# A change to a kernel

A Trainium2 kernel in raw Bass. Each change is traced through the code before it is run; then its result is given, and at the end why.

## The inputs

From the reference program:

~~~python
kernel_name = 'mk_metaformer_d1_conv_nchw2048_r4_c02cf1'
_drawn_inputs = setup_inputs
def setup_inputs(seed: int=0):
    np.random.seed(seed)
    _w = jnp.asarray
    def _rec_inputs():
        import jax
        import jax.numpy as jnp
        _gk = jax.random.key(seed)
        x = -0.0002221 + 1 * jax.random.normal(jax.random.fold_in(_gk, 1), (16, 512, 24, 8), jnp.float32)
        return x
    x = _rec_inputs()
    def _L0_conv_setup():
        import jax, jax.numpy as jnp
        from jax import lax
        import numpy as np
        B, C, H, W = (16, 512, 24, 8)
        CR = C // 8
        key = jax.random.key(seed)
        k1, k2, k3, k4 = jax.random.split(key, 4)
        x = jax.random.normal(k1, (B, C, H, W), dtype=jnp.float32)
        fc1_w = jax.random.normal(k2, (CR, C), dtype=jnp.float32) * (1.0 / np.sqrt(C))
        fc2_w = jax.random.normal(k3, (C, CR), dtype=jnp.float32) * (1.0 / np.sqrt(CR))
        sa_w = jax.random.normal(k4, (1, 2, 7, 7), dtype=jnp.float32) * 0.1
        return {'x': x, 'fc1_w': fc1_w, 'fc2_w': fc2_w, 'sa_w': sa_w}
    _L0_conv_all = _L0_conv_setup()
    _L0_conv_in = {k: v for k, v in _L0_conv_all.items() if k in ('fc1_w', 'fc2_w', 'sa_w')}
    del _L0_conv_all
    def _L0_ffn_setup():
        import jax, jax.numpy as jnp
        import numpy as np
        EPS = 1e-05
        def _bitlinear(x, w):
            rms = jax.lax.rsqrt(jnp.maximum(jnp.mean(w * w), EPS))
            w_quant = jnp.clip(jnp.round(w * rms), -1.0, 1.0) / rms
            w_quant = jax.lax.stop_gradient(w_quant - w) + w
            scale = 127.0 / jnp.maximum(jnp.max(jnp.abs(x), axis=-1, keepdims=True), EPS)
            x_quant = jnp.clip(jnp.round(x * scale), -128.0, 127.0) / scale
            x_quant = jax.lax.stop_gradient(x_quant - x) + x
            return jnp.einsum('bsd,fd->bsf', x_quant, w_quant)
        key = jax.random.key(seed)
        k1, k2, k3 = jax.random.split(key, 3)
        n_embd, d_ff = (512, 2048)
        B, S = (4, 512)
        x = jax.random.normal(k1, (B, S, n_embd), dtype=jnp.float32)
        w1 = jax.random.normal(k2, (d_ff, n_embd), dtype=jnp.float32) * 0.02
        w2 = jax.random.normal(k3, (n_embd, d_ff), dtype=jnp.float32) * 0.02
        return {'x': x, 'w1': w1, 'w2': w2}
    _L0_ffn_all = _L0_ffn_setup()
    _L0_ffn_in = {k: v for k, v in _L0_ffn_all.items() if k in ('w1', 'w2')}
    del _L0_ffn_all
    return {'x': x, 'L0_conv_fc1_w': _L0_conv_in['fc1_w'], 'L0_conv_fc2_w': _L0_conv_in['fc2_w'], 'L0_conv_sa_w': _L0_conv_in['sa_w'], 'L0_ffn_w1': _L0_ffn_in['w1'], 'L0_ffn_w2': _L0_ffn_in['w2']}
def setup_inputs(seed=0):
    import zlib
    import numpy as np
    out = dict(_drawn_inputs(seed))
    spreads = {}
    factors = {}
    for name, (base, spread) in spreads.items():
        noise = np.random.default_rng([zlib.crc32(name.encode()), seed]).standard_normal(out[name].shape)
        drawn = base * np.exp(spread * noise) if base else spread * noise
        out[name] = jnp.asarray(drawn.astype(out[name].dtype))
    for name, factor in factors.items():
        out[name] = (out[name] * factor).astype(out[name].dtype)
    return out
~~~

## The kernel

This version passes the check below. Parts that the changes do not touch are left out, as marked.

~~~python
import concourse.bass as bass
from concourse import mybir
from contextlib import ExitStack
def metaformer_kernel(nc, x, fc1_w, fc2_w, sa_w, w1, w2, out):
    f32, f16, bf16 = mybir.dt.float32, mybir.dt.float16, mybir.dt.bfloat16
    ALU, ACT, AX = mybir.AluOpType, mybir.ActivationFunctionType, mybir.AxisListType
    B, C, H, W = x.shape
    F = w1.shape[0]
    J = fc1_w.shape[0]
    KS = sa_w.shape[2]
    HALO = KS // 2
    P = 128
    IMG = H * W
    TOK = 2 * IMG
    NT = TOK // P
    NC = C // P
    NF = F // P
    FB = F // 512
    NP = B // 2
    ROWS = P // W
    SPLIT = IMG - P
    EPS = 1e-5
    LN_EPS1, LN_EPS2 = 1e-6, 1e-5
    F16_ZERO = 1536.0
    MAGIC = 1.5 * 2 ** 23 + 0x6600
# ... lines 26 to 28 left out
    with ctx:
        def sb(name, shape, dt=f32):
            return ctx.enter_context(nc.sbuf_tensor(name, shape, dt))
        def pb(name, shape, dt=f32):
            return ctx.enter_context(nc.psum_tensor(name, shape, dt))
        def sem(name):
            return ctx.enter_context(nc.semaphore(name))
# ... lines 36 to 54 left out
        TAPS = KS * W
# ... lines 56 to 65 left out
        xt = [sb(f"xt{i}", [P, NT, C]) for i in range(2)]
        v1 = sb("v1", [P, NT, C])
        pv = [sb(f"pv{i}", [P, NT, C]) for i in range(2)]
        t = [sb(f"t{i}", [P, NT, C]) for i in range(2)]
        cen = [sb(f"cen{i}", [P, C]) for i in range(2)]
        xq = [sb(f"xq{i}", [P, NT, NC, P], f16) for i in range(2)]
        GSTEP = F + 8
# ... lines 73 to 99 left out
        sg = [sb(f"sg{i}", [P, NT]) for i in range(2)]
        st2 = sb("st2", [P, 6])
        mv2 = [sb(f"mv2_{i}", [P, 2]) for i in range(2)]
# ... lines 103 to 106 left out
        rec1 = sb("rec1", [P, 1])
        q1 = [sb(f"q1_{i}", [P, 1]) for i in range(2)]
# ... lines 109 to 125 left out
        ROW_COLS = 3 * 2 * W
        BAND_ROWS = ROWS + 2 * HALO
        PER_BANK = 512 // ROW_COLS
# ... lines 129 to 168 left out
        v1_turned = sem("v1_turned")
        max_ready = sem("max_ready")
        mean_ready = sem("mean_ready")
# ... lines 172 to 183 left out
        conv_done = sem("conv_done")
        sg_tanh_ready = sem("sg_tanh_ready")
        stats2_ready = sem("stats2_ready")
        rs2_ready = sem("rs2_ready")
        q1_ready = sem("q1_ready")
        cen_rounded = sem("cen_rounded")
        xq_turned = sem("xq_turned")
        xq_ready = sem("xq_ready")
        h_done = sem("h_done")
        g_ready = sem("g_ready")
        q2_ready = sem("q2_ready")
        s1_ready = sem("s1_ready")
        s2_ready = sem("s2_ready")
# ... lines 197 to 205 left out
        class Pair:
            def __init__(self, c):
                self.c, self.par = c, c % 2
            def at(self, k, more=0):
                return k * self.c + more
            def half(self, k, more=0):
                return k * (self.c // 2) + more
            def plus(self, d):
                return Pair(self.c + d)
        class Tile:
# ... lines 216 to 219 left out
            def at(self, k=1, more=0):
                return self.pair.at(NT * k, self.s * k + more)
            def turns(self, more=0):
                return 16 * (self.at() // 2 + 1 + more)
        SQUARES_BY_VECTOR = [(2,), (2, 3)]
        BY_VECTOR = [(1, 3), (1, 5)]
        BY_SCALAR = [[n for n in range(8) if n not in BY_VECTOR[k]] for k in range(2)]
        def copied(k, n):
            for semaphore, banks in ((w_copied_v, BY_VECTOR), (w_copied_s, BY_SCALAR)):
                if n in banks[k]:
                    return semaphore, k * len(banks[0]) + banks[k].index(n) + 1
        def wait(eng, semaphore, value):
            if value > 0:
                eng.wait_ge(semaphore, value)
        def weight_block(k, n, m):
            return (m // 2, 2 * n + m % 2) if k == 0 else (n // 2, n % 2 * 8 + m)
        def weight_dst(k, n):
            if k == 0:
                return w1T[:, :, 2 * n * P:(2 * n + 2) * P]
            return w2T[:, n % 2 * 8:(n % 2 + 1) * 8, tile_cols(n // 2)]
        def weight_src(k, n):
            return ps_t[n % 2][:, :].rearrange("p (a b) -> p a b", b=2 * P if k == 0 else P)
        def quarter(k, raw, i):
            return raw[:, 4 * i:4 * i + 4, :] if k == 0 else raw[:, i, :]
        OUT_BANK, V1_BANK, XQ_BANK, X_BANK, CA_BANK = [0, 1, 0], [1, 0, 0, 0], [1, 1, 0], [0, 1, 1], [0, 1, 1]
        def wait_all(eng, pairs):
            for semaphore, value in pairs:
                wait(eng, semaphore, value)
        def low_halves(ap):
            return ap.bitcast(f16).rearrange("p (c two) -> p c two", two=2)[:, :, 0]
        def high_words(ap):
            return ap.bitcast(bf16).rearrange("p (n j two) -> p n j two", j=3, two=2)[:, :, :, 1]
        def tile_cols(s):
            return slice(s * P, (s + 1) * P)
        @block.sync
        def _(sp):
            def load_x(pair):
                wait(sp, x_turned, pair.at(NT, -NT))
                for i in range(2):
                    sp.dma_start(x_in[pair.par][:, :, i * IMG:(i + 1) * IMG],
                                 x_v[pair.at(2, i)]).then_inc(x_loaded[pair.par], 16)
            def store_out(pair):
                for i in range(2):
                    wait(sp, out_ready, pair.at(NT, 2 + i))
                    sp.dma_start(out_v[pair.at(2, i)], out_sb[pair.par][:, :, i * IMG:(i + 1) * IMG]).then_inc(out_stored[pair.par], 16)
            for par in range(2):
                sp.sem_inc(out_stored[par], 32)
            sp.wait_ge(taps_zeroed, 1)
            for wi in range(W):
                first = max(0, wi + HALO - (W - 1))
                last = min(KS - 1, wi + HALO)
                slot = (W - 1) - (wi + HALO - first)
                sp.dma_start(taps_rev[wi:TAPS:W, :, slot:slot + last - first + 1],
                             sa_w[0, :, :, first:last + 1].rearrange("c d k -> d c k")).then_inc(taps_loaded, 16)
            w1_v = w1.rearrange("(k p) c -> p k c", p=P)
            w2_v = w2.rearrange("(k p) f -> p k f", p=P)
            for i in range(4):
                sp.dma_start(w1_raw[:, 4 * i:4 * i + 4, :], w1_v[:, 4 * i:4 * i + 4, :]).then_inc(w1_loaded[i], 16)
            load_x(Pair(1))
            for i in range(4):
                sp.dma_start(w2_raw[:, i, :], w2_v[:, i, :]).then_inc(w2_loaded[i], 16)
            load_x(Pair(2))
            def turn_h(tile):
                wait(sp, o_done, tile.at(1, -1))
                for half in range(2):
                    wait(sp, g16_ready, tile.at(2, half + 1))
                    sp.dma_start_transpose(hq[tile.par][:, half * NF // 2:(half + 1) * NF // 2, :],
                                           g16[tile.par][:, half * F // 2:(half + 1) * F // 2]
                                           ).then_inc(h_turned[tile.par][half], 16)
            turn_h(Tile(Pair(0), 0))
            for c in range(NP):
                turn_h(Tile(Pair(c), 1))
                if c > 0:
                    store_out(Pair(c - 1))
                if c < NP - 3:
                    load_x(Pair(c + 3))
                turn_h(Tile(Pair(c), 2))
                if c < NP - 1:
                    turn_h(Tile(Pair(c + 1), 0))
            store_out(Pair(NP - 1))
            for par in range(2):
                sp.wait_ge(out_stored[par], 32 * NP // 2 + 32)
        @block.gpsimd
        def _(pool):
            made = [0]
            def step(ins):
                made[0] += 1
                ins.then_inc(pool_step, 1)
# ... lines 308 to 333 left out
            def weight_rms(k):
                pool.wait_ge(w_ms_ready, k + 1)
                pool.tensor_tensor(w_rms[:, k:k + 1], w_ms[:, k:k + 1], half_pow[:, 0:1], ALU.pow).then_inc(w_rms_ready, 1)
# ... lines 337 to 342 left out
                def __init__(self, done):
                    self.done = done
                def mark(self, ins):
                    self.done += 1
                    ins.then_inc(pool_step, 1)
                def link(self, ins):
                    self.mark(ins)
                    pool.wait_ge(pool_step, self.done)
            chain = Chain(made[0])
            def rstd(out_ap, tmp, var, eps, n, signal):
                chain.link(pool.tensor_scalar(tmp, var, eps, 1.0, ALU.add, ALU.mult))
                pool.tensor_tensor(out_ap, tmp, half_pow[:, 0:n], ALU.pow).then_inc(signal, 1)
            def normalise1(pair, *tiles):
                cols = slice(tiles[0], tiles[-1] + 1)
                wait(pool, stats1_ready, pair.at(NT, tiles[-1] + 1))
                chain.link(pool.tensor_scalar(ve1[:, cols], mv1[:, cols, 1], LN_EPS1, 1.0, ALU.add, ALU.mult))
                chain.mark(pool.tensor_tensor(rs1[:, cols], ve1[:, cols], half_pow[:, cols], ALU.pow))
                chain.link(pool.tensor_scalar(minus_mean[:, cols], mv1[:, cols, 0], -1.0, 0.0, ALU.mult, ALU.add))
                wait(pool, v1_turned, pair.at(NC))
                wait(pool, scaled, pair.at(NT))
                for s in tiles:
                    pool.tensor_scalar(v1[:, s, :], xt[pair.par][:, s, :], minus_mean[:, s:s + 1], rs1[:, s:s + 1],
                                       ALU.add, ALU.mult).then_inc(normed, 1)
            def rstd2(tile):
                wait(pool, stats2_ready, tile.at(1, 1))
                wait(pool, q1_ready, tile.at(1, -1))
                rstd(rs2[tile.par][:, :], ve2[:, :], mv2[tile.par][:, 1:2], LN_EPS2, 1, rs2_ready)
            def round_x(tile):
                wait(pool, q1_ready, tile.at(1, 1))
                c = cen[tile.par]
                pool.tensor_scalar(c[:, :], c[:, :], q1[tile.par][:, 0:1], MAGIC, ALU.mult, ALU.add).then_inc(cen_rounded, 1)
                if tile.at() == 0:
                    pool.wait_ge(w_unit_ready, 1)
                wait(pool, g_ready, tile.at(FB, FB - NT * FB))
                pool.tensor_scalar(s1[tile.pair.par][:, tile.s:tile.s + 1], lim1[:, :], w_unit[:, 0:1], 1.0,
                                   ALU.mult, ALU.mult).then_inc(s1_ready, 1)
            def round_g(tile, halves=range(2)):
                wait(pool, q2_ready, tile.at(1, 1))
                for half in halves:
                    part = g[tile.par][:, half * F // 2:(half + 1) * F // 2]
                    pool.tensor_scalar(part, part, q2[tile.par][:, 0:1], MAGIC, ALU.mult, ALU.add).then_inc(g_rounded, 1)
                if 1 not in halves:
                    return
                if tile.at() == 0:
                    pool.wait_ge(w_unit_ready, 2)
                wait(pool, res_ready, tile.at(1, -2))
                pool.tensor_scalar(s2[tile.third][:, :], lim127[:, :], w_unit[:, 1:2], 1.0,
                                   ALU.mult, ALU.mult).then_inc(s2_ready, 1)
            normalise1(Pair(0), 0, 1, 2)
            weight_rms(0)
# ... lines 393 to 405 left out
            def body(pair, attend, normalise, turn, split):
                nxt, fresh = pair.plus(1), pair.plus(3)
                if normalise:
                    rstd2(Tile(nxt, 0))
                if split:
                    round_g(Tile(pair, 1), (1,))
                if normalise:
                    round_x(Tile(nxt, 0))
                round_g(Tile(pair, 2))
                if normalise:
                    rstd2(Tile(nxt, 1))
                    round_x(Tile(nxt, 1))
                    round_g(Tile(nxt, 0))
                    rstd2(Tile(nxt, 2))
                    round_x(Tile(nxt, 2))
                if turn:
                    normalise1(fresh, 0, 1)
                    round_g(Tile(nxt, 1), (0,))
                    normalise1(fresh, 2)
                elif normalise:
                    round_g(Tile(nxt, 1))
# ... lines 427 to 429 left out
        def _(act):
# ... lines 431 to 433 left out
            act.dma_start(fc2_raw[:, :, :], fc2_w.rearrange("(k p) j -> p k j", p=P)).then_inc(fc_loaded, 16)
            def copy(out_ap, in_ap, signal, func=ACT.Copy, **more):
                act.activation(out_ap, in_ap, func, **more).then_inc(signal, 1)
            def copy_x(tile, bank):
                wait(act, x_turned, tile.at(1, 1))
                wait(act, q1_ready, tile.at(1, 1 - 2 * NT))
                copy(xt[tile.pair.par][:, tile.s, :], front[bank][:, :], xt_ready)
            def token_mean(pair, k, bank):
                wait(act, max_ready, pair.at(NC, k + 1))
                if k == 0:
                    wait(act, fc1_done, pair.at(1))
                for i in range(2):
                    wait(act, mean_ready, pair.at(2 * NC, 2 * k + i - 1))
                    copy(junk_m[:, i, :], front[bank][:, i * IMG:(i + 1) * IMG], mean_ready, scale=1.0 / IMG,
                         accum_out=pooled[:, k, 2 + i:3 + i])
            def gate_channels(pair):
                wait(act, fc2_done, pair.at(1, 1))
                wait(act, ca_ready, pair.at(1))
                copy(ca_tanh[:, :, :], fc2_ps, ca_tanh_ready, ACT.Tanh, scale=0.5)
            def copy_caT(pair):
                wait(act, ca_turned, pair.at(1, 1))
                wait(act, ca_spread, pair.at(NT))
                if pair.c == 0:
                    act.wait_ge(rest_zeroed, 4)
                copy(caT[0:6, :], caT_ps[0:6, :], caT_ready)
            def sum_channels(tile):
                wait(act, scaled, tile.at(1, 1))
                wait(act, stat_ready, tile.pair.at(1, -1))
                wait(act, summed, tile.at())
                copy(junk_p[:, :], pv[tile.pair.par][:, tile.s, :], summed, scale=1.0 / C,
                     accum_out=ch_stat[tile.pair.par][:, tile.s, 0, 0:1])
            def gate_tokens(pair):
                wait(act, conv_sum_ready, pair.at(1, 1))
                copy(sg_tanh[pair.par][:, :], conv_sum[:, :], sg_tanh_ready, ACT.Tanh, scale=0.5)
            def copy_xq(tile, bank):
                wait(act, xq_turned, tile.at(1, 1))
                wait(act, h_done, tile.at(FB, FB - NT * FB))
                copy(xq[tile.pair.par][:, tile.s, :, :],
                     front16[bank][:, 0:C].rearrange("p (k q) -> p k q", k=NC), xq_ready, bias=-F16_ZERO)
            def gelu(tile, gate=None, banks=h_loop, blocks=range(FB)):
                wait(act, s1_ready, tile.at(1, 1))
                for b in blocks:
                    if b == 0 and gate:
                        gate_tokens(gate)
                    if b == 2:
                        wait(act, g16_ready, tile.at(2, -2))
                    wait(act, h_done, tile.at(FB, b + 1))
                    copy(g[tile.par][:, b * 512:(b + 1) * 512], banks[b], g_ready, ACT.Gelu,
                         scale=s1[tile.pair.par][:, tile.s:tile.s + 1])
            def pack_g(tile, half):
                if tile.at() < 2:
                    act.wait_ge(w_turned, 10)
                cols = slice(half * F // 2, (half + 1) * F // 2)
                wait(act, g_rounded, tile.at(2, half + 1))
                wait(act, h_turned[tile.par][half], tile.turns(-1))
                copy(g16[tile.par][:, cols], low_halves(g[tile.par][:, cols]), g16_ready, bias=-F16_ZERO)
            def copy_out(tile, bank):
                wait(act, res_turned, tile.at(1, 1))
                wait(act, out_stored[tile.pair.par], tile.pair.half(32, 32))
                copy(out_sb[tile.pair.par][:, :, tile_cols(tile.s)],
                     front[bank][:, :].rearrange("p (k q) -> p k q", k=NC), out_ready)
            def squares(k, raw, loaded, turns):
                for turn in turns:
                    i = [i for i in range(4) if i not in SQUARES_BY_VECTOR[k]][turn]
                    act.wait_ge(loaded[i], 16)
                    wait(act, squares_done, 3 * k + turn)
                    dst = junk[:, :].rearrange("p (a b) -> p a b", b=C) if k == 0 else junk[:, :]
                    copy(dst, quarter(k, raw, i), squares_done, ACT.Square, accum_out=w_sq[:, k, i:i + 1])
            def copy_weights(k, banks):
                for n in banks:
                    act.wait_ge(w_turned, 8 * k + n + 1)
                    copy(weight_dst(k, n), weight_src(k, n), w_copied_s, ACT.Tanh, scale=16.0,
                         bias=sharp_bias[:, 0:1])
# ... lines 507 to 523 left out
                copy_x(Tile(pair1, s), (s + 1) % 2)
            act.wait_ge(masks_ready, 2)
            copy_weights(0, (0, 2))
            gate_tokens(pair0)
            copy_weights(0, (4, 5, 6, 7))
            squares(1, w2_raw, w2_loaded, (0,))
            copy_xq(Tile(pair0, 0), 0)
            token_mean(pair1, 0, 1)
            squares(1, w2_raw, w2_loaded, (1,))
            gelu(Tile(pair0, 0), None, h_start, (0, 1))
            token_mean(pair1, 1, 1)
            token_mean(pair1, 2, 0)
            gelu(Tile(pair0, 0), None, h_start, (2, 3))
            copy_weights(1, (0,))
            token_mean(pair1, 3, 1)
            copy_weights(1, (2, 3))
            gate_channels(pair1)
            copy_weights(1, (4,))
            copy_xq(Tile(pair0, 1), 0)
            copy_caT(pair1)
            copy_weights(1, (6, 7))
            sum_channels(Tile(pair1, 0))
            gelu(Tile(pair0, 1), None, h_start, (0,))
            sum_channels(Tile(pair1, 1))
            gelu(Tile(pair0, 1), None, h_start, (1,))
            sum_channels(Tile(pair1, 2))
            gelu(Tile(pair0, 1), None, h_start, (2, 3))
            pack_g(Tile(pair0, 0), 0)
            pack_g(Tile(pair0, 0), 1)
            copy_x(Tile(pair2, 0), 1)
            copy_xq(Tile(pair0, 2), 0)
            copy_x(Tile(pair2, 1), 1)
            copy_x(Tile(pair2, 2), 0)
            def body(pair, attend, normalise, turn):
                nxt, att, fresh = pair.plus(1), pair.plus(2), pair.plus(3)
                gelu(Tile(pair, 2), nxt if normalise else None)
                pack_g(Tile(pair, 1), 0)
                if pair.c > 0:
                    copy_out(Tile(pair.plus(-1), 2), OUT_BANK[0])
                if attend:
                    token_mean(att, 0, V1_BANK[0])
                pack_g(Tile(pair, 1), 1)
                if attend:
                    token_mean(att, 1, V1_BANK[1])
                if normalise:
                    copy_xq(Tile(nxt, 0), XQ_BANK[0])
                if attend:
                    token_mean(att, 2, V1_BANK[2])
                if normalise:
                    gelu(Tile(nxt, 0))
                pack_g(Tile(pair, 2), 0)
                copy_out(Tile(pair, 0), OUT_BANK[1])
                if attend:
                    token_mean(att, 3, V1_BANK[3])
                pack_g(Tile(pair, 2), 1)
                if normalise:
                    copy_xq(Tile(nxt, 1), XQ_BANK[1])
                if attend:
                    gate_channels(att)
                if turn:
                    copy_x(Tile(fresh, 0), X_BANK[0])
                    copy_x(Tile(fresh, 1), X_BANK[1])
                if normalise:
                    gelu(Tile(nxt, 1), blocks=(0, 1))
                if attend:
                    copy_caT(att)
                if normalise:
                    gelu(Tile(nxt, 1), blocks=(2, 3))
                if attend:
                    sum_channels(Tile(att, 0))
                    sum_channels(Tile(att, 1))
                if normalise:
                    pack_g(Tile(nxt, 0), 0)
                copy_out(Tile(pair, 1), OUT_BANK[2])
                if attend:
                    sum_channels(Tile(att, 2))
                if turn:
                    copy_x(Tile(fresh, 2), X_BANK[2])
                if normalise:
                    copy_xq(Tile(nxt, 2), XQ_BANK[2])
                    pack_g(Tile(nxt, 0), 1)
# ... lines 605 to 608 left out
        def _(dve):
            class Chain:
                def __init__(self):
                    self.done = 0
                def link(self, ins):
                    self.done += 1
                    ins.then_inc(vector_step, 1)
                    self.wait()
                def mark(self, ins):
                    self.done += 1
                    ins.then_inc(vector_step, 1)
                def wait(self):
                    dve.wait_ge(vector_step, self.done)
            chain = Chain()
            link = chain.link
            def stats1(pair, *tiles):
                channel_stats(pair, *tiles)
                aggregate(pair, *tiles)
            def channel_stats(pair, *tiles):
                for s in tiles:
                    wait(dve, xt_ready, pair.at(NT, s + 1))
                    chain.mark(dve.bn_stats(st1[:, s, :], xt[pair.par][:, s, :]))
            def aggregate(pair, *tiles):
                chain.wait()
                wait(dve, normed, pair.at(NT))
                for s in tiles:
                    dve.bn_aggr(mv1[:, s, :], st1[:, s, :]).then_inc(stats1_ready, 1)
            def token_max(pair, k, bank):
                wait(dve, v1_turned, pair.at(NC, k + 1))
                if k == 0:
                    wait(dve, fc1_done, pair.at(1))
                dve.tensor_reduce(pooled[:, k, 0:2], front[bank][:, 0:TOK].rearrange("p (i t) -> p i t", i=2),
                                  AX.X, ALU.max).then_inc(max_ready, 1)
            def hidden(pair):
                wait(dve, fc1_done, pair.at(1, 1))
                wait(dve, fc2_done, pair.at(1))
                link(dve.tensor_scalar(hid_r[:, :], fc1_ps, 0.0, None, ALU.max))
                if pair.c == 0:
                    dve.wait_ge(rest_zeroed, 2)
                dve.tensor_tensor(hid[0:J, :], hid_r[:, 0:2], hid_r[:, 2:4], ALU.add).then_inc(hid_ready, 1)
            def split_gate(pair):
                wait(dve, ca_tanh_ready, pair.at(1, 1))
                wait(dve, ca_turned, pair.at(1))
                if pair.c == 0:
                    dve.wait_ge(rest_zeroed, 3)
                parts = ca.rearrange("p k i j -> p (k i) j")
                heads = high_words(ca.rearrange("p k i j -> p (k i j)"))
                link(dve.tensor_scalar(parts[:, :, 0], ca_tanh[:, :, :].rearrange("p k i -> p (k i)"), 0.5, 0.5,
                                       ALU.mult, ALU.add))
                link(dve.tensor_tensor(parts[:, :, 1], parts[:, :, 0], heads[:, :, 0], ALU.subtract))
                dve.tensor_tensor(parts[:, :, 2], parts[:, :, 1], heads[:, :, 1], ALU.subtract).then_inc(ca_ready, 1)
            def scale_channels(tile, bank):
                wait(dve, ca_spread, tile.at(1, 1))
                wait(dve, normed, tile.at(1, 1))
                dve.tensor_tensor_reduce(out=pv[tile.pair.par][:, tile.s, :], in0=v1[:, tile.s, :],
                                         in1=front[bank][:, :], scale=1.0, scalar=-3.0e38, op0=ALU.mult,
                                         op1=ALU.max, accum_out=ch_stat[tile.pair.par][:, tile.s, 1, 0:1]
                                         ).then_inc(scaled, 1)
            def split_stats(pair):
                wait(dve, summed, pair.at(NT, NT))
                wait(dve, scaled, pair.at(NT, NT))
                wait(dve, conv_done, pair.at(1))
                flat = ch_stat[pair.par][:, :, :, :]
                parts = flat.rearrange("p s c j -> p (s c) j")
                heads = high_words(flat.rearrange("p s c j -> p (s c j)"))
                link(dve.tensor_tensor(parts[:, :, 1], parts[:, :, 0], heads[:, :, 0], ALU.subtract))
                dve.tensor_tensor(parts[:, :, 2], parts[:, :, 1], heads[:, :, 1], ALU.subtract).then_inc(stat_ready, 1)
            def sum_conv(pair):
                wait(dve, conv_done, pair.at(1, 1))
                wait(dve, sg_tanh_ready, pair.at(1))
                dve.tensor_reduce(conv_sum[:, :], conv_ps, AX.X, ALU.add).then_inc(conv_sum_ready, 1)
            def token_gate(pair):
                wait(dve, sg_tanh_ready, pair.at(1, 1))
                link(dve.tensor_scalar(sg[pair.par][:, :], sg_tanh[pair.par][:, :], 0.5, 0.5, ALU.mult, ALU.add))
            def add_attention(tile):
                par, s = tile.pair.par, tile.s
                t_tile = t[par][:, s, :]
                wait(dve, scaled, tile.at(1, 1))
                wait(dve, xt_ready, tile.at(1, 1))
                wait(dve, res_ready, tile.at(1, 1 - 2 * NT))
                link(dve.scalar_tensor_tensor(t_tile, pv[par][:, s, :], sg[par][:, s:s + 1],
                                              xt[par][:, s, :], ALU.mult, ALU.add))
                link(dve.bn_stats(st2[:, :], t_tile))
                wait(dve, rs2_ready, tile.at(1, -1))
                dve.bn_aggr(mv2[tile.par][:, :], st2[:, :]).then_inc(stats2_ready, 1)
            def centre(tile):
                par, s = tile.pair.par, tile.s
                t_tile, c = t[par][:, s, :], cen[tile.par]
                wait(dve, stats2_ready, tile.at(1, 1))
                wait(dve, xq_turned, tile.at(1, -1))
                link(dve.tensor_scalar(c[:, :], t_tile, mv2[tile.par][:, 0:1], None, ALU.subtract))
                link(dve.tensor_reduce(amax1[:, :], c[:, :], AX.X, ALU.max, apply_absolute_value=True))
                wait(dve, rs2_ready, tile.at(1, 1))
                r = rs2[tile.par][:, 0:1]
                link(dve.tensor_scalar(lim1[:, :], amax1[:, :], r, EPS, ALU.mult, ALU.max))
                link(dve.reciprocal(rec1[:, :], lim1[:, :]))
                wait(dve, cen_rounded, tile.at(1, -1))
                dve.tensor_scalar(q1[tile.par][:, :], rec1[:, :], r, 127.0, ALU.mult, ALU.mult).then_inc(q1_ready, 1)
            def hidden_max(tile, i):
                wait(dve, g_ready, tile.at(FB, (i + 1) * FB // 2))
                if tile.at() < 2:
                    dve.wait_ge(eps_ready, 2)
                first = tile.par * GSTEP
                chain.mark(dve.tensor_reduce(amax2[:, i:i + 1],
                                             w1_room[:, first + i * F // 2:first + (i + 1) * F // 2 + i], AX.X,
                                             ALU.max, apply_absolute_value=True))
            def hidden_scale(tile):
                chain.wait()
                wait(dve, s2_ready, tile.at())
                link(dve.tensor_scalar(lim127[:, :], amax2[:, 0:1], amax2[:, 1:2], 1.0 / 127.0, ALU.max, ALU.mult))
                wait(dve, g_rounded, tile.at(2, -2))
                dve.reciprocal(q2[tile.par][:, :], lim127[:, :]).then_inc(q2_ready, 1)
            def add_ffn(tile):
                wait(dve, o_done, tile.at(1, 1))
                wait(dve, s2_ready, tile.at(1, 1))
                dve.scalar_tensor_tensor(res[tile.par][:, :], ps_o[:, :], s2[tile.third][:, 0:1],
                                         t[tile.pair.par][:, tile.s, :], ALU.mult, ALU.add).then_inc(res_ready, 1)
            def squares(k, raw, loaded):
                for i in SQUARES_BY_VECTOR[k]:
                    dve.wait_ge(loaded[i], 16)
                    part = quarter(k, raw, i)
                    dst = junk_v[:, :].rearrange("p (a b) -> p a b", b=C) if k == 0 else junk_v[:, :]
                    link(dve.tensor_tensor_reduce(out=dst, in0=part, in1=part, scale=1.0, scalar=0.0, op0=ALU.mult,
                                                  op1=ALU.add, accum_out=w_sq[:, k, i:i + 1]))
            def weight_sum(k):
                dve.wait_ge(squares_done, 3 + 2 * k)
                dve.tensor_reduce(w_sum[:, k:k + 1], w_sq[:, k, :], AX.X, ALU.add).then_inc(w_sum_ready, 1)
            def weight_floor(k):
                dve.wait_ge(ms_ready, k + 1)
                dve.tensor_scalar(w_ms[:, k:k + 1], ms_ps[:, k:k + 1], EPS, None, ALU.max).then_inc(w_ms_ready, 1)
            def round_weights(k, raw):
                dve.wait_ge(w_rms_ready, k + 1)
                for i in (0, 2):
                    part = quarter(k, raw, i)
                    dve.tensor_scalar(part, part, w_rms[:, k:k + 1], MAGIC, ALU.mult, ALU.add).then_inc(w_even_rounded, 1)
                if k == 1:
                    dve.reciprocal(w_unit[:, k:k + 1], w_rms[:, k:k + 1]).then_inc(w_unit_ready, 1)
                    return
                link(dve.reciprocal(w_unit[:, k:k + 1], w_rms[:, k:k + 1]))
                dve.tensor_scalar(w_unit[:, k:k + 1], w_unit[:, k:k + 1], 1.0 / 127.0, None,
                                  ALU.mult).then_inc(w_unit_ready, 1)
            def copy_weights(k, banks):
                for n in banks:
                    dve.wait_ge(w_turned, 8 * k + n + 1)
                    dst = weight_dst(k, n)
                    dve.tensor_scalar(dst, weight_src(k, n), F16_ZERO - 1, F16_ZERO + 1, ALU.max,
                                      ALU.min).then_inc(w_clipped, 1)
                    dve.wait_ge(w_clipped, copied(k, n)[1])
                    dve.tensor_scalar(dst, dst, -F16_ZERO, None, ALU.add).then_inc(w_copied_v, 1)
            def make_taps():
# ... lines 759 to 765 left out
                dve.tensor_tensor(taps_split[:, 2], taps_r1[:, :, :], taps_split[:, 1],
                                  ALU.subtract).then_inc(taps_ready, 1)
            def make_bands():
                dve.wait_ge(band_zeroed, 2)
# ... lines 770 to 797 left out
            copy_weights(0, (1,))
            stats1(pair1, 0, 1, 2)
            sum_conv(pair0)
            copy_weights(0, (3,))
            token_gate(pair0)
            add_attention(Tile(pair0, 0))
            centre(Tile(pair0, 0))
            token_max(pair1, 0, 1)
            squares(1, w2_raw, w2_loaded)
            weight_sum(1)
            token_max(pair1, 1, 1)
            weight_floor(1)
            token_max(pair1, 2, 0)
            round_weights(1, w2_raw)
            add_attention(Tile(pair0, 1))
            dve.wait_ge(w_turned, 8)
            for i in range(2):
                dve.memset(g_eps[i], EPS).then_inc(eps_ready, 1)
            token_max(pair1, 3, 1)
            copy_weights(1, (1,))
            hidden(pair1)
            centre(Tile(pair0, 1))
            split_gate(pair1)
            hidden_max(Tile(pair0, 0), 0)
            copy_weights(1, (5,))
            scale_channels(Tile(pair1, 0), 1)
            hidden_max(Tile(pair0, 0), 1)
            scale_channels(Tile(pair1, 1), 0)
            hidden_scale(Tile(pair0, 0))
            scale_channels(Tile(pair1, 2), 1)
            add_attention(Tile(pair0, 2))
            centre(Tile(pair0, 2))
            hidden_max(Tile(pair0, 1), 0)
            hidden_max(Tile(pair0, 1), 1)
            split_stats(pair1)
            hidden_scale(Tile(pair0, 1))
            channel_stats(pair2, 0, 1, 2)
            sum_conv(pair1)
            aggregate(pair2, 0, 1, 2)
            def body(pair, attend, normalise, turn):
                nxt, att, fresh = pair.plus(1), pair.plus(2), pair.plus(3)
                if pair.c > 0:
                    add_ffn(Tile(pair.plus(-1), 2))
                if normalise:
                    token_gate(nxt)
                    add_attention(Tile(nxt, 0))
                    centre(Tile(nxt, 0))
                if attend:
                    token_max(att, 0, V1_BANK[0])
                hidden_max(Tile(pair, 2), 0)
                if attend:
                    token_max(att, 1, V1_BANK[1])
                hidden_max(Tile(pair, 2), 1)
                hidden_scale(Tile(pair, 2))
                if attend:
                    token_max(att, 2, V1_BANK[2])
                add_ffn(Tile(pair, 0))
                if normalise:
                    add_attention(Tile(nxt, 1))
                    centre(Tile(nxt, 1))
                if attend:
                    token_max(att, 3, V1_BANK[3])
                if normalise:
                    hidden_max(Tile(nxt, 0), 0)
                    hidden_max(Tile(nxt, 0), 1)
                if attend:
                    hidden(att)
                if normalise:
                    hidden_scale(Tile(nxt, 0))
                add_ffn(Tile(pair, 1))
                if normalise:
                    add_attention(Tile(nxt, 2))
                if attend:
                    split_gate(att)
                if normalise:
                    centre(Tile(nxt, 2))
                    hidden_max(Tile(nxt, 1), 0)
                if attend:
                    scale_channels(Tile(att, 0), CA_BANK[0])
                    scale_channels(Tile(att, 1), CA_BANK[1])
                if turn:
                    channel_stats(fresh, 0, 1)
                if attend:
                    scale_channels(Tile(att, 2), CA_BANK[2])
                if turn:
                    aggregate(fresh, 0, 1)
                if normalise:
                    hidden_max(Tile(nxt, 1), 1)
                    hidden_scale(Tile(nxt, 1))
                if attend:
                    split_stats(att)
                if turn:
                    channel_stats(fresh, 2)
                if attend:
                    sum_conv(att)
                if turn:
                    aggregate(fresh, 2)
            for c in range(NP):
                body(Pair(c), c < NP - 2, c < NP - 1, c < NP - 3)
            add_ffn(Tile(Pair(NP - 1), 2))
        @block.tensor
        def _(pe):
            def turn_x(tile, bank, freed):
                wait(pe, x_loaded[tile.pair.par], tile.pair.half(32, 32))
                wait_all(pe, freed)
                for k in range(NC):
                    last = pe.transpose(front[bank][:, tile_cols(k)], x_in[tile.pair.par][:, k, tile_cols(tile.s)],
                                        id32[:, :])
                last.then_inc(x_turned, 1)
                return [(xt_ready, tile.at(1, 1))]
            def turn_v1(pair, k, bank, freed):
                wait(pe, normed, pair.at(NT, NT))
                wait_all(pe, freed)
                for s in range(NT):
                    last = pe.transpose(front[bank][:, tile_cols(s)], v1[:, s, tile_cols(k)], id32[:, :])
                last.then_inc(v1_turned, 1)
                return [(mean_ready, pair.at(2 * NC, 2 * k + 2))]
            def fc1(pair):
                wait(pe, max_ready, pair.at(NC, NC))
                wait(pe, mean_ready, pair.at(2 * NC, 2 * NC))
                wait(pe, conv_sum_ready, pair.at(1))
                for k in range(NC):
                    last = pe.matmul(fc1_ps, fc1T[:, k, :], pooled[:, k, :], start=(k == 0), stop=(k == NC - 1))
                last.then_inc(fc1_done, 1)
# ... lines 922 to 952 left out
            def turn_xq(tile, bank, freed):
                wait(pe, cen_rounded, tile.at(1, 1))
                wait_all(pe, freed)
                q = low_halves(cen[tile.par][:, :])
                for k in range(NC):
                    last = pe.transpose(front16[bank][:, tile_cols(k)], q[:, tile_cols(k)], id16[:, :])
                last.then_inc(xq_turned, 1)
                return [(xq_ready, tile.at(1, 1))]
            def ffn_in(tile, banks=h_loop, blocks=range(FB)):
# ... lines 962 to 1024 left out
            def weights_ready(k):
                pe.wait_ge(*copied(k, BY_VECTOR[k][-1]))
                pe.wait_ge(*copied(k, BY_SCALAR[k][-1]))
# ... lines 1028 to 1085 left out
            def body(pair, attend, normalise, turn):
                nxt, att, fresh = pair.plus(1), pair.plus(2), pair.plus(3)
                a = [(xq_ready, pair.at(NT, NT))]
                b = [(xt_ready, att.at(NT, NT))] if attend else [(scaled, NP * NT), (out_ready, pair.at(NT, -2))]
                if attend:
                    a = a + b
                ffn_in(Tile(pair, 2))
                if pair.c > 0:
                    a = turn_res(Tile(pair.plus(-1), 2), OUT_BANK[0], a)
                if attend:
                    b = turn_v1(att, 0, V1_BANK[0], b)
                ffn_out(Tile(pair, 0), (0, 1))
                if attend:
                    a = turn_v1(att, 1, V1_BANK[1], a)
                ffn_out(Tile(pair, 0), (2,))
                if normalise:
                    b = turn_xq(Tile(nxt, 0), XQ_BANK[0], b)
                ffn_out(Tile(pair, 0), (3,))
                if attend:
                    a = turn_v1(att, 2, V1_BANK[2], a)
                if normalise:
                    ffn_in(Tile(nxt, 0))
                b = turn_res(Tile(pair, 0), OUT_BANK[1], b)
                if attend:
                    a = turn_v1(att, 3, V1_BANK[3], a)
                ffn_out(Tile(pair, 1), (0, 1))
                ffn_out(Tile(pair, 1), (2,))
                if normalise:
                    b = turn_xq(Tile(nxt, 1), XQ_BANK[1], b)
                if attend:
                    fc1(att)
                ffn_out(Tile(pair, 1), (3,))
                if attend:
                    if turn:
                        a = turn_x(Tile(fresh, 0), X_BANK[0], a)
                    fc2(att)
                    if turn:
                        b = turn_x(Tile(fresh, 1), X_BANK[1], b)
                if normalise:
                    ffn_in(Tile(nxt, 1), blocks=(0, 1))
                if attend:
                    turn_ca(att)
                if normalise:
                    ffn_in(Tile(nxt, 1), blocks=(2, 3))
                if attend:
                    a = spread_ca(Tile(att, 0), CA_BANK[0], a)
                    b = spread_ca(Tile(att, 1), CA_BANK[1], b)
                ffn_out(Tile(pair, 2), (0,))
                a = turn_res(Tile(pair, 1), OUT_BANK[2], a)
                if attend:
                    b = spread_ca(Tile(att, 2), CA_BANK[2], b)
                ffn_out(Tile(pair, 2), (1, 2))
                if turn:
                    b = turn_x(Tile(fresh, 2), X_BANK[2], b)
                if normalise:
                    a = turn_xq(Tile(nxt, 2), XQ_BANK[2], a)
                ffn_out(Tile(pair, 2), (3,))
                if attend:
                    conv(att)
# ... lines 1145 to 1147 left out
_INS = ["x", "L0_conv_fc1_w", "L0_conv_fc2_w", "L0_conv_sa_w", "L0_ffn_w1", "L0_ffn_w2"]
def kernel(**inputs):
# ... lines 1150 to 1155 left out
    for name in _INS:
        a = _np.ascontiguousarray(inputs[name])
        arrays[f"in_{name}"] = a
        args.append(nc.dram_tensor(f"in_{name}", a.shape, _mybir.dt.from_np(a.dtype), kind="ExternalInput").ap())
    shape = inputs["x"].shape
    args.append(nc.dram_tensor("out_0", shape, _mybir.dt.float32, kind="ExternalOutput").ap())
# ... lines 1162 to 1165 left out
~~~

## The check

Each version is built for the chip and then run in the instruction-level simulator with its race detector on. The run must end, and the outputs must be finite and agree with the reference within bounds. A version can fail by a data race, a semaphore race, a deadlock, NaN or inf, wrong values, a read of memory that it has not written, or a refusal by the build. The simulator fills memory that was never written with NaN and refuses most reads of bytes that still belong to an earlier tile.

## Change 1, to the kernel above

~~~diff
--- before.py
+++ after.py
@@ -187,6 +187,7 @@
         rs2_ready = sem("rs2_ready")
         q1_ready = sem("q1_ready")
         cen_rounded = sem("cen_rounded")
+        cen_ready = sem("cen_ready")
         xq_turned = sem("xq_turned")
         xq_ready = sem("xq_ready")
         h_done = sem("h_done")
@@ -411,12 +412,12 @@
                     round_g(Tile(pair, 1), (1,))
                 if normalise:
                     round_x(Tile(nxt, 0))
+                    rstd2(Tile(nxt, 1))
                 round_g(Tile(pair, 2))
                 if normalise:
-                    rstd2(Tile(nxt, 1))
                     round_x(Tile(nxt, 1))
+                    rstd2(Tile(nxt, 2))
                     round_g(Tile(nxt, 0))
-                    rstd2(Tile(nxt, 2))
                     round_x(Tile(nxt, 2))
                 if turn:
                     normalise1(fresh, 0, 1)
@@ -439,7 +440,7 @@
                 wait(act, q1_ready, tile.at(1, 1 - 2 * NT))
                 copy(xt[tile.pair.par][:, tile.s, :], front[bank][:, :], xt_ready)
             def token_mean(pair, k, bank):
-                wait(act, max_ready, pair.at(NC, k + 1))
+                wait(act, v1_turned, pair.at(NC, k + 1))
                 if k == 0:
                     wait(act, fc1_done, pair.at(1))
                 for i in range(2):
@@ -465,6 +466,11 @@
             def gate_tokens(pair):
                 wait(act, conv_sum_ready, pair.at(1, 1))
                 copy(sg_tanh[pair.par][:, :], conv_sum[:, :], sg_tanh_ready, ACT.Tanh, scale=0.5)
+            def centre(tile):
+                wait(act, stats2_ready, tile.at(1, 1))
+                wait(act, xq_turned, tile.at(1, -1))
+                copy(cen[tile.par][:, :], t[tile.pair.par][:, tile.s, :], cen_ready, ACT.Identity, scale=-1.0,
+                     bias=mv2[tile.par][:, 0:1])
             def copy_xq(tile, bank):
                 wait(act, xq_turned, tile.at(1, 1))
                 wait(act, h_done, tile.at(FB, FB - NT * FB))
@@ -527,6 +533,7 @@
             gate_tokens(pair0)
             copy_weights(0, (4, 5, 6, 7))
             squares(1, w2_raw, w2_loaded, (0,))
+            centre(Tile(pair0, 0))
             copy_xq(Tile(pair0, 0), 0)
             token_mean(pair1, 0, 1)
             squares(1, w2_raw, w2_loaded, (1,))
@@ -538,6 +545,7 @@
             token_mean(pair1, 3, 1)
             copy_weights(1, (2, 3))
             gate_channels(pair1)
+            centre(Tile(pair0, 1))
             copy_weights(1, (4,))
             copy_xq(Tile(pair0, 1), 0)
             copy_caT(pair1)
@@ -548,6 +556,7 @@
             gelu(Tile(pair0, 1), None, h_start, (1,))
             sum_channels(Tile(pair1, 2))
             gelu(Tile(pair0, 1), None, h_start, (2, 3))
+            centre(Tile(pair0, 2))
             pack_g(Tile(pair0, 0), 0)
             pack_g(Tile(pair0, 0), 1)
             copy_x(Tile(pair2, 0), 1)
@@ -556,7 +565,10 @@
             copy_x(Tile(pair2, 2), 0)
             def body(pair, attend, normalise, turn):
                 nxt, att, fresh = pair.plus(1), pair.plus(2), pair.plus(3)
-                gelu(Tile(pair, 2), nxt if normalise else None)
+                gelu(Tile(pair, 2), nxt if normalise else None, blocks=(0, 1, 2))
+                if normalise:
+                    centre(Tile(nxt, 0))
+                gelu(Tile(pair, 2), blocks=(3,))
                 pack_g(Tile(pair, 1), 0)
                 if pair.c > 0:
                     copy_out(Tile(pair.plus(-1), 2), OUT_BANK[0])
@@ -570,7 +582,9 @@
                 if attend:
                     token_mean(att, 2, V1_BANK[2])
                 if normalise:
-                    gelu(Tile(nxt, 0))
+                    gelu(Tile(nxt, 0), blocks=(0,))
+                    centre(Tile(nxt, 1))
+                    gelu(Tile(nxt, 0), blocks=(1, 2, 3))
                 pack_g(Tile(pair, 2), 0)
                 copy_out(Tile(pair, 0), OUT_BANK[1])
                 if attend:
@@ -584,7 +598,9 @@
                     copy_x(Tile(fresh, 0), X_BANK[0])
                     copy_x(Tile(fresh, 1), X_BANK[1])
                 if normalise:
-                    gelu(Tile(nxt, 1), blocks=(0, 1))
+                    gelu(Tile(nxt, 1), blocks=(0,))
+                    centre(Tile(nxt, 2))
+                    gelu(Tile(nxt, 1), blocks=(1,))
                 if attend:
                     copy_caT(att)
                 if normalise:
@@ -691,19 +707,16 @@
                 link(dve.bn_stats(st2[:, :], t_tile))
                 wait(dve, rs2_ready, tile.at(1, -1))
                 dve.bn_aggr(mv2[tile.par][:, :], st2[:, :]).then_inc(stats2_ready, 1)
-            def centre(tile):
-                par, s = tile.pair.par, tile.s
-                t_tile, c = t[par][:, s, :], cen[tile.par]
-                wait(dve, stats2_ready, tile.at(1, 1))
-                wait(dve, xq_turned, tile.at(1, -1))
-                link(dve.tensor_scalar(c[:, :], t_tile, mv2[tile.par][:, 0:1], None, ALU.subtract))
+            def limit(tile):
+                c = cen[tile.par]
+                wait(dve, cen_ready, tile.at(1, 1))
                 link(dve.tensor_reduce(amax1[:, :], c[:, :], AX.X, ALU.max, apply_absolute_value=True))
                 wait(dve, rs2_ready, tile.at(1, 1))
                 r = rs2[tile.par][:, 0:1]
                 link(dve.tensor_scalar(lim1[:, :], amax1[:, :], r, EPS, ALU.mult, ALU.max))
                 link(dve.reciprocal(rec1[:, :], lim1[:, :]))
                 wait(dve, cen_rounded, tile.at(1, -1))
-                dve.tensor_scalar(q1[tile.par][:, :], rec1[:, :], r, 127.0, ALU.mult, ALU.mult).then_inc(q1_ready, 1)
+                dve.tensor_scalar(q1[tile.par][:, :], rec1[:, :], r, -127.0, ALU.mult, ALU.mult).then_inc(q1_ready, 1)
             def hidden_max(tile, i):
                 wait(dve, g_ready, tile.at(FB, (i + 1) * FB // 2))
                 if tile.at() < 2:
@@ -801,7 +814,7 @@
             copy_weights(0, (3,))
             token_gate(pair0)
             add_attention(Tile(pair0, 0))
-            centre(Tile(pair0, 0))
+            limit(Tile(pair0, 0))
             token_max(pair1, 0, 1)
             squares(1, w2_raw, w2_loaded)
             weight_sum(1)
@@ -816,7 +829,7 @@
             token_max(pair1, 3, 1)
             copy_weights(1, (1,))
             hidden(pair1)
-            centre(Tile(pair0, 1))
+            limit(Tile(pair0, 1))
             split_gate(pair1)
             hidden_max(Tile(pair0, 0), 0)
             copy_weights(1, (5,))
@@ -826,7 +839,7 @@
             hidden_scale(Tile(pair0, 0))
             scale_channels(Tile(pair1, 2), 1)
             add_attention(Tile(pair0, 2))
-            centre(Tile(pair0, 2))
+            limit(Tile(pair0, 2))
             hidden_max(Tile(pair0, 1), 0)
             hidden_max(Tile(pair0, 1), 1)
             split_stats(pair1)
@@ -836,56 +849,56 @@
             aggregate(pair2, 0, 1, 2)
             def body(pair, attend, normalise, turn):
                 nxt, att, fresh = pair.plus(1), pair.plus(2), pair.plus(3)
-                if pair.c > 0:
-                    add_ffn(Tile(pair.plus(-1), 2))
                 if normalise:
                     token_gate(nxt)
                     add_attention(Tile(nxt, 0))
-                    centre(Tile(nxt, 0))
+                hidden_max(Tile(pair, 2), 0)
+                if normalise:
+                    limit(Tile(nxt, 0))
                 if attend:
                     token_max(att, 0, V1_BANK[0])
-                hidden_max(Tile(pair, 2), 0)
                 if attend:
                     token_max(att, 1, V1_BANK[1])
                 hidden_max(Tile(pair, 2), 1)
+                if normalise:
+                    add_attention(Tile(nxt, 1))
                 hidden_scale(Tile(pair, 2))
                 if attend:
                     token_max(att, 2, V1_BANK[2])
                 add_ffn(Tile(pair, 0))
                 if normalise:
-                    add_attention(Tile(nxt, 1))
-                    centre(Tile(nxt, 1))
+                    limit(Tile(nxt, 1))
+                    hidden_max(Tile(nxt, 0), 0)
                 if attend:
                     token_max(att, 3, V1_BANK[3])
                 if normalise:
-                    hidden_max(Tile(nxt, 0), 0)
                     hidden_max(Tile(nxt, 0), 1)
                 if attend:
                     hidden(att)
                 if normalise:
+                    add_attention(Tile(nxt, 2))
                     hidden_scale(Tile(nxt, 0))
                 add_ffn(Tile(pair, 1))
-                if normalise:
-                    add_attention(Tile(nxt, 2))
                 if attend:
                     split_gate(att)
                 if normalise:
-                    centre(Tile(nxt, 2))
-                    hidden_max(Tile(nxt, 1), 0)
+                    limit(Tile(nxt, 2))
                 if attend:
                     scale_channels(Tile(att, 0), CA_BANK[0])
                     scale_channels(Tile(att, 1), CA_BANK[1])
+                if normalise:
+                    hidden_max(Tile(nxt, 1), 0)
+                if attend:
+                    scale_channels(Tile(att, 2), CA_BANK[2])
                 if turn:
                     channel_stats(fresh, 0, 1)
-                if attend:
-                    scale_channels(Tile(att, 2), CA_BANK[2])
-                if turn:
                     aggregate(fresh, 0, 1)
                 if normalise:
                     hidden_max(Tile(nxt, 1), 1)
                     hidden_scale(Tile(nxt, 1))
                 if attend:
                     split_stats(att)
+                add_ffn(Tile(pair, 2))
                 if turn:
                     channel_stats(fresh, 2)
                 if attend:
@@ -894,7 +907,6 @@
                     aggregate(fresh, 2)
             for c in range(NP):
                 body(Pair(c), c < NP - 2, c < NP - 1, c < NP - 3)
-            add_ffn(Tile(Pair(NP - 1), 2))
         @block.tensor
         def _(pe):
             def turn_x(tile, bank, freed):
@@ -911,7 +923,7 @@
                 for s in range(NT):
                     last = pe.transpose(front[bank][:, tile_cols(s)], v1[:, s, tile_cols(k)], id32[:, :])
                 last.then_inc(v1_turned, 1)
-                return [(mean_ready, pair.at(2 * NC, 2 * k + 2))]
+                return [(max_ready, pair.at(NC, k + 1)), (mean_ready, pair.at(2 * NC, 2 * k + 2))]
             def fc1(pair):
                 wait(pe, max_ready, pair.at(NC, NC))
                 wait(pe, mean_ready, pair.at(2 * NC, 2 * NC))
~~~

### Trace

1. The hunks in order.
   - New semaphore `cen_ready`.
   - Pool `body`: `rstd2(Tile(nxt, 1))` moves ahead of `round_g(Tile(pair, 2))`, and `rstd2(Tile(nxt, 2))` ahead of `round_g(Tile(nxt, 0))`. Touches `ve2`, `rs2`, `rs2_ready`.
   - ScalarE `token_mean` waits on `v1_turned` instead of `max_ready`. Touches `front` banks and `pooled`.
   - New ScalarE `centre`: writes `cen`, reads `t` and `mv2`, increments `cen_ready`.
   - Three prologue calls of it; in `body` three calls, with the `gelu` calls split by blocks.
   - VectorE `centre` becomes `limit`: the subtract goes, with its waits on `stats2_ready` and `xq_turned`; `q1` gets factor -127.0.
   - VectorE `body` reordered; `add_ffn(Tile(pair, 2))` moves to the end of its own pair.
   - `turn_v1` returns both `max_ready` and `mean_ready`.

2. Arithmetic of `centre`. ScalarE computes `func(scale * in + bias)`, so with `scale=-1.0` and `bias=mv2[...][:, 0:1]` it stores mean - t, the negative of the old value, in one rounding. `apply_absolute_value=True` leaves `amax1` unchanged. `q1` is rec * r * -127, so `c * q1 + MAGIC` in `round_x` has the old sign. The operands are fp32 SBUF and a [P, 1] bias, which the engine takes. Values agree.

3. Who writes `cen` before `limit` reads it? For tile i, ScalarE increments `cen_ready` on the activation, and `limit` waits for i+1. Pool overwrites after `q1_ready` i+1, which follows the linked reduce. ScalarE's write for i+2 waits `xq_turned` at `tile.at(1, -1)`, that is i+1, so the transpose of tile i has finished. Write, read, rewrite, transpose and next write form one chain.

4. `t` and `mv2` as read by ScalarE. `t` is written under a link before `bn_aggr(...).then_inc(stats2_ready, 1)`, and `centre` waits `stats2_ready` i+1. `bn_aggr` of tile i+2 rewrites `mv2[par]`; could ScalarE still be reading tile i? On VectorE `limit(i)` and `limit(i+1)` come before `add_attention(i+2)`, and `limit(i)` waited for `cen_ready`. The Pool read of `mv2` is covered by `wait(dve, rs2_ready, tile.at(1, -1))`. The removed `stats2_ready` wait also kept `st2` from being rewritten early; `cen_ready` follows `stats2_ready` on ScalarE, so a `limit` between two `add_attention` calls still orders it.

5. Pool reorder. `ve2` is single. Between `rstd2(nxt, 1)` and `rstd2(nxt, 2)` stands `round_x(nxt, 1)`, which waits `q1_ready`, which follows `rs2_ready` of that tile. `lim1` is read by Pool for `s1`; `limit` of the next tile writes it after `rs2_ready` of its own tile, and `round_x(i-1)` still precedes `rstd2(i)`. `rs2[par]` is rewritten after `q1_ready` at i-1, so `limit(i-2)` has read it. These close.

6. Does `rstd2(nxt, 1)` now block `round_g(pair, 2)` in a cycle? It needs `add_attention(nxt, 1)`, behind `limit(nxt, 0)`, `token_max(att, 0)` and `(att, 1)`, and `hidden_max(pair, 2)`. `limit(nxt, 0)` needs ScalarE `centre(nxt, 0)`, after `gelu` blocks 0 to 2 of (pair, 2), whose `g16_ready` wait was met in the previous body. `token_max(att, 1)` needs `turn_v1(att, 1)`, freed by `copy_out(pair-1, 2)`, behind `pack_g(pair, 1)` half 0, rounded in the previous body. None needs `round_g(pair, 2)`. No cycle.

7. `rstd2(nxt, 2)` before `round_g(nxt, 0)`: it needs `add_attention(nxt, 2)`, behind `hidden(att)`, hence `fc1`, hence `turn_xq(nxt, 1)` and `token_mean(att, 3)`. The first needs `round_x(nxt, 1)`, earlier on Pool; the second sits behind `pack_g(pair, 2, 0)`, whose `round_g(pair, 2)` is earlier too. `limit(nxt, 2)` needs ScalarE `centre(nxt, 2)`, placed before `copy_caT`, and `copy_x` before it needs only `turn_x`. `split_gate` precedes `limit(nxt, 2)`, so `turn_ca` is fed. It moves forward.

8. `add_ffn(pair, 2)` at the end of `body`. It waits `o_done` for that tile, behind `turn_xq(nxt, 2)` and `turn_x(fresh, 2)`. Those need `scaled(att, 2)`, `round_x(nxt, 2)` and `copy_out(pair, 1)`, all fed by earlier VectorE work; Pool's `round_g(nxt, 0)` needs `q2_ready` from `hidden_scale(nxt, 0)`, also earlier. `conv(att)` comes after on TensorE, and `sum_conv` after on VectorE. `res[par]` of tile i-2 was read by `turn_res(pair, 0)`, issued before; MATMULs complete in order. At c = NP-1 the tile is finished inside `body`, so the removed tail call is not missed. `res_ready` counts stay in tile order.

9. `amax2`: is a column overwritten before use? `hidden_scale(pair, 2)` links its read before `hidden_max(nxt, 0)`; `hidden_scale(nxt, 0)` before `hidden_max(nxt, 1)`. Each `hidden_scale` starts with `chain.wait()`. Not overwritten.

10. Prologue. ScalarE `centre(pair0, 0)` waits for `add_attention(pair0, 0)`, which needs only `gate_tokens(pair0)`, earlier. `centre(pair0, 1)` follows `copy_weights(1, (2, 3))` and `gate_channels(pair1)`, fed by VectorE `copy_weights(1, (1,))` and `hidden`, both ahead of `limit(pair0, 1)`. `centre(pair0, 2)` follows `gelu(pair0, 1)` and `sum_channels(pair1, 2)`, whose `scaled` is earlier on VectorE. The TensorE and Pool prologue lines are left out, so whether `turn_xq(pair0, 2)` stands behind `ffn_in(pair0, 1)` is not visible; ScalarE's own order, `copy_xq(pair0, 2)` after `gelu(pair0, 1)`, fits that.

11. `token_mean`. ScalarE and VectorE now both start on `v1_turned`, so they may read one `front` bank at once. Bytes: both only read it, and `pooled` columns 0:2 and 2:4 are disjoint. `fc1` waits both counts; for the next pair `k == 0` has `fc1_done` on both engines. Reuse of the bank: `turn_v1` returns `max_ready` k+1 and `mean_ready` 2k+2, and the printed `body` passes those lists to `turn_v1`, `turn_xq` and `turn_x`, which call `wait_all`. So no write meets a reader.

12. Is the read pair itself a fault? The Trainium skill's PSUM page says that two engines on the same bank and quadrant collide on the chip, ScalarE read with VectorE read included. Nothing in the new code orders these two reads: both have v1_turned k+1 and neither waits for the other. The check here is a simulator's race detector, and a data race in memory requires a write. Whether its bank-conflict test counts two reads does not follow from the printed lines. This is the one open exposure, and it would show as B.

13. Forecast. The dependency chains for `cen`, `mv2`, `t`, `lim1` and `res` close, the sign is restored, and the order of the five queues advances in a middle trip and in the last. The riskiest new access is the parallel read of a `front` bank; its reuse is closed by `return [(max_ready, pair.at(NC, k + 1)), (mean_ready, ...)]`. If reads against reads are counted as a conflict, it fails as B; otherwise it is expected to pass.

Verdict before the run: it passes the check (chance of passing: 66 in 100).

### Result

The version failed with a data race.

~~~text
PsumBankConflict: PSUM bank conflict (core 0): Activation READ(front0) and the earlier DVE READ(front0) both use PSUM bank 5, partitions 0-31, and nothing orders them: the earlier instruction is DVE instruction #26 and engine Activation is only synchronized with DVE instructions through #20.
Prior Instruction I-1846 : DVE TensorReduce wait:S[v1_turned]>=1 out=[dt.float32@pooled_set:[[16, 128], [1, 2]]] in=[dt.float32@front0_set:[[512, 128], [192, 2], [1, 192]]] op=AluOpType.max axis=AxisListType.X  update:S[max_ready]++1
Current Instruction I-764 : ACT Activation wait:S[v1_turned]>=1 out=[dt.bfloat16@junk_m_set:[[384, 128], [1, 192]], dt.float32@pooled_set+2:[[16, 128], [1, 1]]] in=[dt.float32@front0_set:[[512, 128], [1, 192]], 0, 0.005208333333333333, 0] func=ActivationFunctionType.Copy  update:S[mean_ready]++1
~~~

## Trying a fix

Step 12 of the trace already names this fault. Activation I-764 is `token_mean(pair1, 0, 1)`, and DVE instruction #26, I-1846, is `token_max(pair1, 0, 1)`. Both wait only for `v1_turned` 1; Activation is synchronized with DVE through #20. Waiting for `max_ready` again, in the shared helper, orders every such pair.

~~~diff
--- before.py
+++ after.py
@@ -441,5 +441,5 @@
                 copy(xt[tile.pair.par][:, tile.s, :], front[bank][:, :], xt_ready)
             def token_mean(pair, k, bank):
-                wait(act, v1_turned, pair.at(NC, k + 1))
+                wait(act, max_ready, pair.at(NC, k + 1))
                 if k == 0:
                     wait(act, fc1_done, pair.at(1))
~~~

`max_ready` k+1 follows both the transpose and the DVE read, so the two reads of `front` cannot overlap. The new risk is a cycle with the reordered VectorE body. `token_max(att, 2)` needs `add_attention(nxt, 1)`, and `token_max(att, 3)` needs `limit(nxt, 1)` and `hidden_max(nxt, 0)` half 0; their ScalarE feeds precede the matching means. The other moved calls keep their links, but left-out TensorE lines leave some doubt. Chance of passing: 88 in 100.

The patched version passed the check.

The try misplaces the instructions. It calls I-764 "`token_mean(pair1, 0, 1)`" and I-1846 "`token_max(pair1, 0, 1)`", but `pair.at(NC, k + 1)` is 5 for pair 1, k = 0; `S[v1_turned]>=1` and `front0` belong to pair 0, whose calls are left out.

The one-line patch still orders these two reads in every pair, because it sits in the helper `token_mean`, and it gives up their overlap. That pair 0 goes through this helper is read from the operands in the message, since the call is left out; the passing run agrees with it. The run passed, in the simulator and not on a chip; `max_ready` in `turn_v1`'s list is now redundant.

## Why change 1 failed

The rule that decides the case is one of access, reads included: ScalarE and VectorE may not touch one PSUM bank and quadrant unless something orders them. The message states it, and so does the Trainium skill's page on PSUM. Before the change, `wait(act, max_ready, pair.at(NC, k + 1))` made ScalarE's read follow VectorE's reduce.

A chip would be exposed as well: that page reports overlapping ScalarE and VectorE reads of one bank and quadrant raising `PSUM_COLLISION` on 20/20 executes, mostly with wrong data. This kernel on a chip: not run.

The trace in hindsight. Step 12 reached the rule and then left it open: "a data race in memory requires a write" and "does not follow from the printed lines". The first does not hold for this check, which reports a bank conflict between two reads as a data race; the PSUM page that the step cited includes reads against reads. Step 11 had already stated that both engines start on `v1_turned`, so the conflict followed from the printed code and that page. Step 13 named the condition, but the verdict leaned, without saying why, on reads being exempt.

Two side remarks also say more than the code does, without bearing on the failure. Step 7 says that `copy_x` "needs only `turn_x`", but `copy_x` also waits for `q1_ready`; for `(fresh, 0)` and `(fresh, 1)` that is the count of `(nxt, 0)` and `(nxt, 1)`, whose `limit` calls stand earlier on VectorE. Step 10 says that `add_attention(pair0, 0)` "needs only `gate_tokens(pair0)`", but it also waits for `scaled` and `xt_ready` of that tile, whose producing calls are left out.

Step 11's remark that bank reuse is closed by `max_ready` and `mean_ready` holds, yet it protects only the next writer, not the two readers from each other. The patched version keeps the `centre`/`limit` split, the Pool and VectorE reorders and the moved `add_ffn`, and it passed in the simulator, so the run did not contradict the chains of steps 3 to 9.

To carry over. When a change replaces one engine's wait on another engine's completion by a wait on their common producer, check whether both then touch one PSUM bank and quadrant; two reads by ScalarE and VectorE that nothing else orders conflict just as a read and a write do.
